# A change to a kernel

A Trainium2 kernel in raw Bass. Each change is traced through the code before it is run; then its result is given, and at the end why.

## The inputs

From the reference program:

~~~python
kernel_name = 'mk_cond_resid_d4_seqx_r8_8d15ba'
~~~

The reference program's inputs, by name, type and shape:

~~~text
x: float32 [128, 32, 128]
cond_1024: float32 [128, 128]
L0_cond_W_f: float32 [128, 128]
L0_cond_b_f: float32 [128]
L0_cond_W_i: float32 [128, 128]
L0_cond_b_i: float32 [128]
L0_cond_W_h: float32 [128, 128]
L0_cond_b_h: float32 [128]
L1_cond_W_router: float32 [8, 256]
L1_cond_router_bias: float32 [8]
L1_cond_s_w1: float32 [2, 256, 128]
L1_cond_s_w3: float32 [2, 256, 128]
L1_cond_s_w2: float32 [2, 128, 256]
L1_cond_r_w1: float32 [8, 128, 128]
L1_cond_r_w2: float32 [8, 128, 128]
L2_cond_weight: float32 [128, 128]
L3_cond_base_layer: float32 [128, 128]
L3_cond_w1: float32 [128, 128]
L3_cond_b1: float32 [128]
L3_cond_w2: float32 [128, 2048]
L3_cond_b2: float32 [2048]
L3_cond_ln_g: float32 [128]
L3_cond_ln_b: float32 [128]
~~~

## The kernel

This version passes the check below. Parts that the changes do not touch are left out, as marked.

~~~python
from contextlib import ExitStack
import concourse.bass as bass
from concourse import mybir
F32 = mybir.dt.float32
F32R = mybir.dt.float32r
BF16 = mybir.dt.bfloat16
ALU = mybir.AluOpType
ACT = mybir.ActivationFunctionType
AX_X = mybir.AxisListType.X
P = 128
B, S = 128, 32
N = B * S
NE, NS = 8, 4
RANK = 8
EPS = 1e-8
LN_EPS = 1e-5
GATE_EPS = 1e-9
BIG = 1e30
BANK = 512
TILES = ((0, 512), (512, 1024), (1536, 1024), (2560, 1024), (3584, 512))
NT = len(TILES)
T = 1024
TB = T // S
PAD = S + 1
NK = NS + NE
LAG = 3
NTT = N // P
GP = B // 16
V_BF, V_BI, V_BH, V_LNG, V_LNB, V_B1, V_B2 = 0, 1, 2, 3, 4, 5, 6
V_COLS = V_B2 + 2 * RANK
AHEAD = 3
UP, SIDE, XUP, XDOWN, DOWN = 0, NS, 2 * NS, 2 * NS + NE, 2 * NS + 2 * NE
SPLIT_BLOCKS = 2 * NS + NE
SPLITS = ((), (5, 6, 7, 8, 9, 10), (4, 5, 6, 7, 8, 9, 10),
          (2, 3, 4, 5, 6, 7, 8, 9, 10), (4, 5, 6, 7, 8, 9, 10))
SPLIT_LIST = [(t, k) for t in range(len(TILES)) for k in SPLITS[t]]
W1C = (3 * NS + 2 * NE) * P
WARM = 7
WARM_AE, WARM_H, WARM_XA = 5, 3, 5
LATE = 3
GATES_AT = (3, 2, 2, 2, 2)
MOD_AT, RANK_AT, LAST_AT = (4, 4, 4, 4, 4), (6, 6, 6, 6, 7), (8, 8, 8, 8, 9)
SIGMOID_AT = (9, 9, 9, 9, 9)
INITIAL_AT, SCALING_AT, ADD_AT, WEIGH_AT, HIDDEN_AT = (
    (3, 1, 1, 1, 1), (4, 2, 2, 2, 2), (5, 3, 3, 3, 3), (5, 4, 4, 4, 4), (6, 6, 6, 6, 6))
ROUND_X0_AT, SPLIT_X0_AT = (6, 6, 6, 6, 6), (8, 8, 8, 8, 8)
ROUND_X1_AT, SPLIT_X1_AT = (8, 8, 8, 8, 8), (9, 9, 9, 9, 9)
XBT_AT = 8
C1_AT = 1
USES = ["f0", "i0", "c0", "f1", "i1", "ae", "xb", "logits0"]
for _t in range(NT):
    for _k in range(NK):
        if _k == GATES_AT[_t]:
            USES.append(f"gates{_t}")
        if _t > 0 or _k >= NS:
            USES.append(f"z{_t}.{_k}")
        if _k < NS:
            USES.append(f"g{_t}.{_k}")
        if _t == 0 and _k == C1_AT:
# ... lines 60 to 71 left out
PAIRS = 3
PLACE = {name: (i % PAIRS, i // PAIRS) for i, name in enumerate(USES)}
UP_BANK, SIDE_BANK = slice(0, BANK), slice(BANK, 2 * BANK)
def build(nc, xT, w0, w1, w2, w3, cond, condT, wr, vec, rbias, outT, gates_dram):
    with ExitStack() as ctx:
        def sb(name, shape, dt=F32):
            return ctx.enter_context(nc.sbuf_tensor(name, shape, dt))
        def sem(name):
            return ctx.enter_context(nc.semaphore(name))
        X = sb("X", [P, N])
        xs_hi = [sb(f"xs_hi{i}", [P, T], F32R) for i in range(2)]
        xs_lo = [sb(f"xs_lo{i}", [P, T], F32R) for i in range(2)]
        w1_hi = sb("w1_hi", [P, SPLIT_BLOCKS * P], F32R)
        w1_lo = sb("w1_lo", [P, SPLIT_BLOCKS * P], F32R)
# ... lines 86 to 106 left out
        w3_sb = sb("w3_sb", [P, P + 2 * P * RANK])
        XA = sb("XA", [P, T])
        XBT = sb("XBT", [P, T])
# ... lines 110 to 119 left out
        BT = P // S
# ... lines 121 to 128 left out
        hT = sb("hT", [P, B])
# ... lines 130 to 138 left out
        w1_raw = post[:, 0:SPLIT_BLOCKS * P]
        XB = X[:, TILES[LATE][0]:TILES[LATE][0] + T]
        gate_rows = [g_rows[:, e, :] for e in range(5)] + [w3_sb[:, P + i * T:P + (i + 1) * T] for i in range(2)]
        ROWS = len(gate_rows)
# ... lines 143 to 156 left out
            def steps(self, padded):
                return padded.rearrange("p (b s) -> p b s", s=PAD)[:, :, 1:PAD]
# ... lines 159 to 170 left out
        pair = [ctx.enter_context(nc.psum_tensor(f"pair{i}", [P, T], F32)) for i in range(PAIRS)]
        acc = ctx.enter_context(nc.psum_tensor("acc", [P, T], F32))
# ... lines 173 to 178 left out
        blank_ready = sem("blank_ready")
        const_step, ident_ready, tile_mask = sem("const_step"), sem("ident_ready"), sem("tile_mask")
        scan_consts, own_ready, seeded = sem("scan_consts"), sem("own_ready"), sem("seeded")
        filled = [sem(f"pair_filled{i}") for i in range(PAIRS)]
        up_filled, up_drained = sem("up_filled"), sem("up_drained")
        drained = [sem(f"pair_drained{i}") for i in range(PAIRS)]
        fourth_ready, cl_full, cl_spread = sem("fourth_ready"), sem("cl_full"), sem("cl_spread")
        ln_stats, ln_var, ln_log, ln_rs, ln_out = (sem(f"ln{i}") for i in range(5))
        ae_scaled, h_full, h_biased, h_erf = (sem(n) for n in ("ae_scaled", "h_full", "h_biased", "h_erf"))
        xa_full, xa_read = sem("xa_full"), sem("xa_read")
        mod_in, d_full, d_log, d_ready, w2_ready = (
            sem("mod_in"), sem("d_full"), sem("d_log"), sem("d_ready"), sem("w2_ready"))
        gate_sum, log_sum, recip_sum = sem("gate_sum"), sem("log_sum"), sem("recip_sum")
        f_normed, f_padded, info = sem("f_normed"), sem("f_padded"), sem("info")
        init_scan, x_initial, scaling = sem("init_scan"), sem("x_initial"), sem("scaling")
        weighed, hidden, x1_ready = sem("weighed"), sem("hidden"), sem("x1_ready")
        x1_hi, x1_lo = sem("x1_hi"), sem("x1_lo")
        w1_rounded, w1_split = sem("w1_rounded"), sem("w1_split")
        route_step, gates_made = sem("route_step"), sem("gates_made")
        gates_out, gated = sem("gates_out"), sem("gated")
        gates_in = [sem(f"gates_in{e}") for e in range(NE)]
        chunk_done = sem("chunk_done")
        hid_hi, hid_lo = sem("hid_hi"), sem("hid_lo")
        h_added = sem("h_added")
        x0_rounded, x0_split = sem("x0_rounded"), sem("x0_split")
        w0_rounded, w0_split, wd_rounded, wd_split = (
            sem("w0_rounded"), sem("w0_split"), sem("wd_rounded"), sem("wd_split"))
# ... lines 206 to 210 left out
        END = NT - 1
        END_N = TILES[END][1]
        END_PIECES = [(h, slice(h * END_N // 2, (h + 1) * END_N // 2)) for h in range(2)]
        def at(h):
            return slice(h * BANK, h * BANK + END_N // 2)
        def tile(buf, t):
            c0, n = TILES[t]
            return buf[:, c0:c0 + n]
        def by_batch(ap):
            return ap.rearrange("p (b s) -> p b s", s=S)
        def per_batch(tab, c0, n):
            return tab[:, c0 // S:(c0 + n) // S].unsqueeze(2).to_broadcast([P, n // S, S])
        def w1_of(i):
            return w1_hi[:, i * P:(i + 1) * P], w1_lo[:, i * P:(i + 1) * P]
        def w1_third(i):
            return slice(i * NE * P, (i + 1) * NE * P)
        def wait_filled(eng, name):
            s, n = PLACE[name]
            eng.wait_ge(filled[s], n + 1)
            return pair[s], drained[s]
        def wait_drained(eng, name):
            s, n = PLACE[name]
            eng.wait_ge(drained[s], n + 1)
        def take_pair(pe, name):
            s, n = PLACE[name]
            if n > 0:
                pe.wait_ge(drained[s], n)
            return pair[s], filled[s]
        def split_count(t, k):
            return SPLIT_LIST.index((t, k)) + 1
        def wait_x1(eng, t):
            if t < 2:
                eng.wait_ge(x1_ready, t + 1)
            else:
                eng.wait_ge(h_added, 16 * (t - 1))
        block = ctx.enter_context(nc.Block())
        @block.sync
        def _(sp):
            sp.dma_start(w0_sb[:, :], w0).then_inc(w0_in, 16)
            sp.dma_start(condT_sb[:, :], condT).then_inc(small_in, 16)
            sp.dma_start(wr_sb[:, :], wr).then_inc(small_in, 16)
            sp.dma_start(w2_sb[:, :], w2).then_inc(w2_in, 16)
            sp.dma_start(cond_sb[:, :], cond).then_inc(cond_in, 16)
            sp.dma_start(tile(X, 1), tile(xT, 1)).then_inc(x_in[1], 16)
            sp.dma_start(w3_sb[:, :], w3).then_inc(w3_in, 16)
            sp.dma_start(w1_raw[:, w1_third(0)], w1[:, w1_third(0)]).then_inc(w1_in[0], 16)
            sp.dma_start(wd_sb[:, :], w1[:, XDOWN * P:W1C]).then_inc(wd_in, 16)
            sp.dma_start(w1_raw[:, w1_third(1)], w1[:, w1_third(1)]).then_inc(w1_in[1], 16)
            for t in range(2, NT):
                if t != LATE:
                    sp.dma_start(tile(X, t), tile(xT, t)).then_inc(x_in[t], 16)
            for t in range(NT):
                c0, n = TILES[t]
                at = gates_dram[NE * c0:NE * (c0 + n)]
                wait_drained(sp, f"gates{t}")
                sp.dma_start(at.rearrange("(r c) -> r c", c=P), gates_T[0:routes[t].w, :]).then_inc(gates_out, 16)
                sp.wait_ge(gates_out, 16 * (t + 1))
                for e in range(NE):
                    row = t * NE + e
                    if e >= AHEAD:
                        sp.wait_ge(gated, row - AHEAD + 1)
                    elif t > 0:
                        sp.wait_ge(gated, t * NE)
                    if t == 0 and row == 5:
                        sp.wait_ge(xa_full, 1)
                    if t == 0 and row == 6:
                        wait_filled(sp, "xb")
                    sp.dma_start(gate_rows[row % ROWS][:, 0:n], at[e * n:(e + 1) * n].partition_broadcast(P)).then_inc(
                        gates_in[e], 16)
                if t == 0:
                    wait_filled(sp, "xbT")
                    sp.dma_start(tile(X, LATE), tile(xT, LATE)).then_inc(x_in[LATE], 16)
                if t > 0:
                    wait_drained(sp, f"last{t - 1}")
                    sp.dma_start(tile(outT, t - 1), tile(X, t - 1)).then_inc(y_out, 16)
            for h, c in END_PIECES:
                sp.wait_ge(end_y, h + 1)
                sp.dma_start(tile(outT, END)[:, c], tile(X, END)[:, c]).then_inc(y_out, 16)
            sp.wait_ge(y_out, 16 * (NT + 1))
        @block.gpsimd
        def _(pool):
            pool.dma_start(rb_sb[:, :], rbias.partition_broadcast(P)).then_inc(rbias_in, 16)
            nc.gpsimd.memset(eps_c[:, 0:1], EPS).then_inc(const_step, 1)
            nc.gpsimd.memset(eps_c[:, 1:2], LN_EPS).then_inc(const_step, 1)
            nc.gpsimd.memset(ident[:, :], 0.0).then_inc(const_step, 1)
            pool.wait_ge(const_step, 3)
            nc.gpsimd.affine_select(out=ident[:, :], in_=ident[:, :], compare_op=ALU.not_equal, fill=1.0,
                                    base=0, pattern=[[-1, P]], channel_multiplier=1).then_inc(ident_ready, 1)
            nc.gpsimd.memset(of_tile[:, :], 1.0).then_inc(tile_mask, 1)
            pool.wait_ge(tile_mask, 1)
            nc.gpsimd.affine_select(out=of_tile[:, :], in_=of_tile[:, :], compare_op=ALU.is_ge, fill=0.0,
                                    base=0, pattern=[[-BT, NTT]], channel_multiplier=1).then_inc(tile_mask, 1)
            pool.wait_ge(tile_mask, 2)
            nc.gpsimd.affine_select(out=of_tile[:, :], in_=of_tile[:, :], compare_op=ALU.is_ge, fill=0.0,
                                    base=BT - 1, pattern=[[BT, NTT]], channel_multiplier=-1).then_inc(tile_mask, 1)
            def seed(t):
                l, b0 = layer0[t], TILES[t][0] // S
                nc.gpsimd.tensor_copy(l.seeds.rearrange("p (b s) -> p b s", s=PAD)[:, :, 0:1],
                                      condT_sb[:, b0:b0 + l.nb].unsqueeze(2)).then_inc(seeded, 1)
# ... lines 310 to 312 left out
            nc.gpsimd.memset(mask_H[:, :], 1.0).then_inc(scan_consts, 1)
            pool.wait_ge(scan_consts, 4)
            pool.wait_ge(small_in, 16 * 2)
            seed(0)
            nc.gpsimd.memset(ones_R[:, :].rearrange("p (b s) -> p b s", s=PAD)[:, :, 0:1], 1.0).then_inc(scan_consts, 1)
# ... lines 318 to 320 left out
            for e in range(NE):
                nc.gpsimd.memset(rank_e[:, e:e + 1], float(NE - e)).then_inc(scan_consts, 1)
            pool.wait_ge(scan_consts, 8)
            seed(1)
            nc.gpsimd.memset(own[:, :, :], 1.0).then_inc(own_ready, 1)
            pool.wait_ge(own_ready, 1)
            nc.gpsimd.affine_select(out=own[:, :, :], in_=own[:, :, :], compare_op=ALU.is_ge, fill=0.0,
                                    base=0, pattern=[[-RANK, 16], [0, S]], channel_multiplier=1).then_inc(own_ready, 1)
            pool.wait_ge(own_ready, 2)
            nc.gpsimd.affine_select(out=own[:, :, :], in_=own[:, :, :], compare_op=ALU.is_ge, fill=0.0,
                                    base=RANK - 1, pattern=[[RANK, 16], [0, S]],
                                    channel_multiplier=-1).then_inc(own_ready, 1)
            def add_hidden(t):
                pool.wait_ge(x_initial, t + 1)
                pool.wait_ge(hidden, t + 1)
                pool.dma_start(tile(X, t), layer0[t].F, accum_op=ALU.add).then_inc(h_added, 16)
            pool.wait_ge(wd_rounded, 2)
            pool.dma_start(wd_lo[:, :], wd_sb[:, :], accum_op=ALU.add).then_inc(wd_split, 16)
            for t in range(1, NT):
                if t + 1 < NT:
                    pool.wait_ge(init_scan, t + 1)
                    seed(t + 1)
                    add_hidden(t + 1)
        @block.scalar
        def _(a):
            a.dma_start(tile(X, 0), tile(xT, 0)).then_inc(x_in[0], 16)
# ... lines 347 to 349 left out
            a.wait_ge(const_step, 2)
            def gates(t, between=None):
                l = layer0[t]
                if t >= 2:
                    wait_x1(a, t - 1)
                ps, read = wait_filled(a, f"f{t}")
                nc.scalar.activation(l.F, ps[:, 0:l.n], ACT.Sigmoid, bias=vec_sb[:, V_BF:V_BF + 1]).then_inc(read, 1)
                if between is not None:
                    between()
                ps, read = wait_filled(a, f"i{t}")
                nc.scalar.activation(l.G[:, 0:l.n], ps[:, 0:l.n], ACT.Sigmoid,
                                     bias=vec_sb[:, V_BI:V_BI + 1]).then_inc(read, 1)
            def reciprocal(t):
                l = layer0[t]
# ... lines 364 to 367 left out
            def add_eps(t):
                l = layer0[t]
                a.wait_ge(f_normed, t + 1)
                nc.scalar.activation(l.steps(l.fp), l.steps(l.fp), ACT.Identity,
                                     bias=eps_c[:, 0:1]).then_inc(f_padded, 1)
            def scores(t):
                ps, read = wait_filled(a, f"logits{t}")
                nc.scalar.activation(routes[t].flat_S, ps[:, 0:routes[t].w], ACT.Sigmoid).then_inc(read, 1)
            def store_gates(t):
                ps, read = wait_filled(a, f"gates{t}")
                if t > 0:
                    a.wait_ge(gates_out, 16 * t)
                nc.scalar.copy(gates_T[0:routes[t].w, :], ps[0:routes[t].w, 0:P]).then_inc(read, 1)
            def activate(t, k):
                n = TILES[t][1]
                if t == 0 and k < NS:
                    a.wait_ge(up_filled, k + 1)
                    ps = pair[PLACE[f"g0.{k}"][0]][:, UP_BANK]
                    nc.scalar.activation(act[:, k, 0:n], ps, ACT.Silu).then_inc(up_drained, 1)
                    return
                ps, read = wait_filled(a, f"z{t}.{k}")
                old = (t, k - 4) if k >= 4 else (t - 1, k + NK - 4)
                if old[0] >= 1 and old[1] in SPLITS[old[0]]:
                    a.wait_ge(hid_lo, split_count(*old))
                elif old[0] >= 0:
                    a.wait_ge(chunk_done, old[0] * NK + old[1] + 1)
                nc.scalar.activation(act[:, k % 4, 0:n], ps[:, 0:n], ACT.Silu if k < NS else ACT.Gelu).then_inc(read, 1)
            def round_hidden(t, k):
                n = TILES[t][1]
                if k < NS:
                    wait_drained(a, f"g{t}.{k}")
                else:
                    a.wait_ge(gated, t * NE + k - NS + 1)
                c = split_count(t, k)
                if c > LAG:
                    old = SPLIT_LIST[c - 1 - LAG]
                    a.wait_ge(chunk_done, old[0] * NK + old[1] + 1)
                i = (split_count(t, k) - 1) % LAG
                nc.scalar.copy(h_hi[:, i, 0:n], act[:, k % 4, 0:n]).then_inc(hid_hi, 1)
            def round_first_input(t):
                a.wait_ge(x_in[t], 16)
                if t > 2:
                    wait_filled(a, f"c{t - 1}")
                nc.scalar.copy(x0_hi[:, 0:TILES[t][1]], tile(X, t)).then_inc(x0_rounded, 1)
            def round_input(t):
                wait_x1(a, t)
                if t >= 3:
                    wait_filled(a, f"z{t - 2}.{NK - 1}")
                nc.scalar.copy(xs_hi[t % 2][:, 0:TILES[t][1]], tile(X, t)).then_inc(x1_hi, 1)
            def round_w1(i):
                a.wait_ge(w1_in[i], 16)
                nc.scalar.copy(w1_hi[:, w1_third(i)], w1_raw[:, w1_third(i)]).then_inc(w1_rounded, 1)
            def scale_cond():
                ps, _ = wait_filled(a, "ae")
                nc.scalar.activation(aeT[:, :], ps[:, 0:B], ACT.Identity, bias=vec_sb[:, V_LNB:V_LNB + 1],
                                     scale=vec_sb[:, V_LNG:V_LNG + 1]).then_inc(ae_scaled, 1)
            def hidden_erf():
                a.wait_ge(h_full, 1)
                ps = pair[PLACE["ae"][0]][:, BANK:BANK + B]
                nc.scalar.activation(h_z, ps, ACT.Identity, bias=vec_sb[:, V_B1:V_B1 + 1]).then_inc(h_biased, 1)
                a.wait_ge(h_biased, 1)
                nc.scalar.activation(h_e, h_z, ACT.Erf, scale=0.5 ** 0.5).then_inc(h_erf, 1)
            def generated(ps, dst, col):
                for r in range(RANK):
                    done = nc.scalar.activation(dst.rearrange("p (b r) -> p r b", r=RANK)[:, r, :],
                                                ps[:, r * B:(r + 1) * B], ACT.Identity, scale=0.5,
                                                bias=vec_sb[:, col + r:col + r + 1])
                return done
            def output(t):
                n = TILES[t][1]
                ps, read = wait_filled(a, f"last{t}")
                nc.scalar.copy(tile(X, t), ps[:, 0:n]).then_inc(read, 1)
            gates(0)
            a.preload_act_table_set("natural_log_exp_and_others")
# ... lines 442 to 444 left out
            a.wait_ge(d_full, 1)
            nc.scalar.activation(dT[:, :], d_ps, ACT.Ln, bias=eps_c[:, 0:1]).then_inc(d_log, 1)
            a.wait_ge(ln_log, 1)
            nc.scalar.activation(rs[:, 1:2], rs[:, 0:1], ACT.Exp, scale=-0.5).then_inc(ln_rs, 1)
            a.wait_ge(d_log, 1)
            nc.scalar.activation(dT[:, :], dT[:, :], ACT.Exp, scale=-0.5).then_inc(d_ready, 1)
            add_eps(0)
            a.preload_act_table_set("sigmoid_and_others")
            scale_cond()
            gates(1, hidden_erf)
            ps, read = wait_filled(a, "xb")
            generated(ps, XB, V_B2 + RANK).then_inc(read, 1)
            scores(0)
            nc.scalar.copy(w0_hi[:, :], w0_sb[:, :]).then_inc(w0_rounded, 1)
            for t in range(NT):
                if t + 1 < NT:
                    a.preload_act_table_set("natural_log_exp_and_others")
                    reciprocal(t + 1)
                a.preload_act_table_set("silu_and_others")
                for k in range(NS):
                    if k == GATES_AT[t]:
                        store_gates(t)
                    activate(t, k)
                    if t == 0 and k == 1:
                        a.wait_ge(xa_full, 1)
                        generated(acc, XA[:, :], V_B2).then_inc(xa_read, 1)
                    if k - 1 in SPLITS[t]:
                        round_hidden(t, k - 1)
                    if k == (2 if t == 0 else 1) and t + 1 < NT:
                        add_eps(t + 1)
                a.preload_act_table_set("gelu_and_others")
                for k in range(NS, NK):
                    activate(t, k)
                    if k - 1 in SPLITS[t]:
                        round_hidden(t, k - 1)
                    if k == ROUND_X0_AT[t] and t + 2 < NT:
                        round_first_input(t + 2)
                    if t == 0:
                        if k == XBT_AT:
                            ps, read = wait_filled(a, "xbT")
                            nc.scalar.copy(XBT[:, :], ps[:, :]).then_inc(read, 1)
                        if k in (7, 8):
                            round_w1(k - 7)
# ... lines 488 to 506 left out
        def _(v):
            nc.vector.memset(blank, 0.0).then_inc(blank_ready, 1)
            v.wait_ge(ident_ready, 1)
            nc.vector.tensor_reduce(fourth[:, :], ident[:, :].rearrange("p (t q) -> p q t", q=BT), AX_X,
                                    ALU.add).then_inc(fourth_ready, 1)
            v.wait_ge(fourth_ready, 1)
            nc.vector.tensor_copy(quarter[:, :, :],
# ... lines 514 to 532 left out
            def candidate(t):
                l = layer0[t]
                ps, read = wait_filled(v, f"c{t}")
                wait_drained(v, f"i{t}")
                nc.vector.scalar_tensor_tensor(out=l.C, in0=ps[:, 0:l.n], scalar=vec_sb[:, V_BH:V_BH + 1],
                                               in1=l.G[:, 0:l.n], op0=ALU.add, op1=ALU.mult).then_inc(read, 1)
            def normalise(t):
                normalise_forget(t)
                normalise_input(t)
            def normalise_forget(t):
                l = layer0[t]
                v.wait_ge(recip_sum, t + 1)
                nc.vector.tensor_tensor(l.steps(l.fp), by_batch(l.F), by_batch(l.Sum[:, 0:l.n]),
                                        ALU.mult).then_inc(f_normed, 1)
            def normalise_input(t):
                l = layer0[t]
                wait_drained(v, f"c{t}")
                nc.vector.tensor_tensor(l.C, l.C, l.Sum[:, 0:l.n], ALU.mult).then_inc(info, 1)
            def scan_initial(t):
                l = layer0[t]
                v.wait_ge(f_padded, t + 1)
                v.wait_ge(seeded, t + 1)
                v.wait_ge(info, t + 1)
                nc.vector.tensor_tensor_scan(l.Sum, l.fp, l.seeds, 0.0, ALU.mult, ALU.add).then_inc(init_scan, 1)
            def scan_scaling(t):
                l = layer0[t]
                nc.vector.tensor_tensor_scan(l.G[:, ::-1], l.fp[:, ::-1], l.ones[:, ::-1], 1.0, ALU.mult,
                                             ALU.add).then_inc(scaling, 1)
            def add_initial(t):
                l = layer0[t]
                v.wait_ge(init_scan, t + 1)
                nc.vector.tensor_tensor(by_batch(tile(X, t)), by_batch(tile(X, t)), l.steps(l.Sum),
                                        ALU.add).then_inc(x_initial, 1)
            def weigh(t):
                l = layer0[t]
                v.wait_ge(scaling, t + 1)
                nc.vector.tensor_tensor(by_batch(l.C), by_batch(l.C), l.steps(l.G), ALU.mult).then_inc(weighed, 1)
            def accumulate(t):
                l = layer0[t]
                v.wait_ge(weighed, t + 1)
                nc.vector.tensor_tensor_scan(l.F, l.mask, l.C, 0.0, ALU.mult, ALU.add).then_inc(hidden, 1)
            def first_residual(t):
                l = layer0[t]
                v.wait_ge(hidden, t + 1)
                v.wait_ge(x_initial, t + 1)
                nc.vector.tensor_tensor(tile(X, t), tile(X, t), l.F, ALU.add).then_inc(x1_ready, 1)
            def split_input(t):
                n = TILES[t][1]
                v.wait_ge(x1_hi, t)
                nc.vector.tensor_tensor(xs_lo[t % 2][:, 0:n], tile(X, t), xs_hi[t % 2][:, 0:n].bitcast(F32),
                                        ALU.subtract).then_inc(x1_lo, 1)
            def split_w1(i):
                v.wait_ge(w1_rounded, i + 1)
                c = w1_third(i)
                nc.vector.tensor_tensor(w1_lo[:, c], w1_raw[:, c], w1_hi[:, c].bitcast(F32),
                                        ALU.subtract).then_inc(w1_split, 1)
            steps = [0]
            def link(ins):
                beside(ins)
                v.wait_ge(route_step, steps[0])
            def beside(ins):
                steps[0] += 1
                ins.then_inc(route_step, 1)
            def over_e(r, m):
                return m.unsqueeze(2).to_broadcast([P, r.nt, NE])
            def each_t(r, m):
                return m.unsqueeze(1).to_broadcast([P, r.nt, NE])
# ... lines 600 to 605 left out
            def route_first(t):
                r = routes[t]
                wait_drained(v, f"logits{t}")
                link(nc.vector.tensor_tensor(r.SEL, r.S, each_t(r, rb_sb[:, :]), ALU.add))
                best(r, r.OH1, r.red[:, 0, :], r.red[:, 1, :])
            def route_second(t):
                r = routes[t]
                link(nc.vector.scalar_tensor_tensor(out=r.SEL, in0=r.OH1, scalar=-BIG, in1=r.SEL,
                                                    op0=ALU.mult, op1=ALU.add))
                best(r, r.OH2, r.red[:, 2, :], r.red[:, 3, :])
            def route_gates(t):
                r = routes[t]
                total, share, half = r.red[:, 4, :], r.red[:, 5, :], r.red[:, 0, :]
                link(nc.vector.tensor_tensor(r.OH1, r.OH1, r.OH2, ALU.add))
                link(nc.vector.tensor_tensor(r.TMP, r.S, r.OH1, ALU.mult))
                link(nc.vector.tensor_reduce(total, r.TMP, AX_X, ALU.add))
                beside(nc.vector.tensor_scalar(half, total, GATE_EPS, 0.5, ALU.is_le, ALU.mult))
                link(nc.vector.tensor_scalar(share, total, GATE_EPS, None, ALU.add))
                link(nc.vector.reciprocal(share, share))
                link(nc.vector.scalar_tensor_tensor(out=share, in0=total, scalar=GATE_EPS, in1=share,
                                                    op0=ALU.is_gt, op1=ALU.mult))
                beside(nc.vector.tensor_tensor(r.TMP, r.TMP, over_e(r, share), ALU.mult))
                link(nc.vector.tensor_tensor(r.OH1, r.OH1, over_e(r, half), ALU.mult))
                if t > 0:
                    wait_filled(v, f"gates{t - 1}")
                nc.vector.tensor_tensor(r.out, r.TMP, r.OH1, ALU.add).then_inc(gates_made, 1)
            def multiply(t, k):
                n = TILES[t][1]
                if t == 0 and k < NS:
                    v.wait_ge(up_drained, k + 1)
                    ps, read = wait_filled(v, f"g0.{k}")
                    nc.vector.scalar_tensor_tensor(out=act[:, k, 0:n], in0=ps[:, SIDE_BANK], scalar=0.5,
                                                   in1=act[:, k, 0:n], op0=ALU.mult, op1=ALU.mult).then_inc(read, 1)
                    return
                wait_drained(v, f"z{t}.{k}")
                h = act[:, k % 4, 0:n]
                if k >= NS:
                    e = k - NS
                    v.wait_ge(gates_in[e], 16 * (t + 1))
                    nc.vector.tensor_tensor(h, h, gate_rows[(t * NE + e) % ROWS][:, 0:n], ALU.mult).then_inc(gated, 1)
                    return
                ps, read = wait_filled(v, f"g{t}.{k}")
                nc.vector.scalar_tensor_tensor(out=h, in0=ps[:, 0:n], scalar=0.5, in1=h, op0=ALU.mult,
                                               op1=ALU.mult).then_inc(read, 1)
            def split_hidden(t, k):
                n = TILES[t][1]
                c = split_count(t, k)
                i = (c - 1) % LAG
                v.wait_ge(hid_hi, c)
                nc.vector.tensor_tensor(h_lo[:, i, 0:n], act[:, k % 4, 0:n], h_hi[:, i, 0:n].bitcast(F32),
                                        ALU.subtract).then_inc(hid_lo, 1)
            def split_first_input(t):
                n = TILES[t][1]
                v.wait_ge(x0_rounded, t - 1)
                nc.vector.tensor_tensor(x0_lo[:, 0:n], tile(X, t), x0_hi[:, 0:n].bitcast(F32),
                                        ALU.subtract).then_inc(x0_split, 1)
# ... lines 662 to 668 left out
            def modulate(t):
                c0, n = TILES[t]
                v.wait_ge(x2_ready, t + 1)
                nc.vector.tensor_tensor(by_batch(xm[:, 0:n]), by_batch(tile(X, t)), per_batch(ysT, c0, n),
                                        ALU.mult).then_inc(xm_ready, 1)
# ... lines 674 to 682 left out
            def mask_rank(t):
                n = TILES[t][1]
                if t == 0:
                    v.wait_ge(own_ready, 3)
                else:
                    wait_filled(v, f"last{t - 1}")
                ps, read = wait_filled(v, f"rank{t}")
                nc.vector.tensor_tensor(um[:, 0:n].rearrange("p (g n) -> p g n", n=BANK),
                                        ps[:, 0:n].rearrange("p (g n) -> p g n", n=BANK),
                                        own[:, :, :].rearrange("p b s -> p (b s)").unsqueeze(1)
                                        .to_broadcast([P, n // BANK, BANK]), ALU.mult).then_inc(read, 1)
            modulation()
            sum_gates(0)
# ... lines 696 to 711 left out
            nc.vector.scalar_tensor_tensor(out=hT[:, :], in0=h_e, scalar=1.0, in1=h_z, op0=ALU.add,
                                           op1=ALU.mult).then_inc(wait_filled(v, "ae")[1], 1)
            weigh(0)
            accumulate(0)
            first_residual(0)
            sum_gates(1)
            v.wait_ge(rbias_in, 16)
            route_first(0)
            route_second(0)
            route_gates(0)
            normalise_forget(1)
            for t in range(NT):
                more = t + 1 < NT
                if t > 0 and more:
                    normalise(t + 1)
                for k in range(NK):
                    if t > 0 and k == MOD_AT[t] + 1:
                        third_residual(t - 1)
                    if t > 0 and k == RANK_AT[t] + 1:
                        mask_rank(t - 1)
                    multiply(t, k)
                    if k - 1 in SPLITS[t]:
                        split_hidden(t, k - 1)
                    if t == 0 and k == 2:
                        v.wait_ge(w0_rounded, 1)
                        nc.vector.tensor_tensor(w0_lo[:, :], w0_sb[:, :], w0_hi[:, :].bitcast(F32),
                                                ALU.subtract).then_inc(w0_split, 1)
                    if t > 0:
                        if k == 0:
                            second_residual(t - 1)
                        if k == 1:
# ... lines 743 to 764 left out
                        if k == SIGMOID_AT[t]:
                            route_first(t + 1)
                            if t + 2 < NT:
                                sum_gates(t + 2)
                            route_second(t + 1)
                        if k == SIGMOID_AT[t] + 1 and t + 2 < NT:
                            candidate(t + 2)
                        if k == SIGMOID_AT[t] + 2:
                            route_gates(t + 1)
                    if t == 0 and k in (9, 10):
                        split_w1(k - 9)
            c0, n = TILES[END]
            for h, c in END_PIECES:
                p0, pn = c0 + c.start, c.stop - c.start
                v.wait_ge(chunk_done, NT * NK)
                wait_filled(v, f"last{END - 1}")
                nc.vector.scalar_tensor_tensor(out=tile(X, END)[:, c], in0=acc[:, c], scalar=0.25, in1=tile(X, END)[:, c],
                                               op0=ALU.mult, op1=ALU.add).then_inc(end_x2, 1)
                v.wait_ge(end_x2, h + 1)
                nc.vector.tensor_tensor(by_batch(xm[:, c]), by_batch(tile(X, END)[:, c]), per_batch(ysT, p0, pn),
                                        ALU.mult).then_inc(end_xm, 1)
            ps = pair[PLACE[f"mod{END}"][0]]
            for h, c in END_PIECES:
# ... lines 788 to 791 left out
                v.wait_ge(end_mul, h + 1)
                nc.vector.tensor_tensor(tile(X, END)[:, c], tile(X, END)[:, c], xm[:, c], ALU.add).then_inc(end_x3, 1)
            ps = pair[PLACE[f"rank{END}"][0]]
            for h, c in END_PIECES:
# ... lines 796 to 799 left out
        def _(pe):
            def pieces(n):
                return [slice(i, i + BANK) for i in range(0, n, BANK)]
            def split_product(ps, w_hi, w_lo, x_hi, x_lo, n, first=True, last=True, before_lo=None):
                for w, x in ((w_hi, x_hi), (w_lo, x_hi), (w_hi, x_lo)):
                    if x is x_lo and before_lo is not None:
                        before_lo()
                    for c in pieces(n):
                        mm = nc.tensor.matmul(ps[:, c], w, x[:, c], start=first and w is w_hi and x is x_hi,
                                              stop=last and x is x_lo)
                return mm
            def whole_product(ps, w, x, n, first=True, last=True):
                for c in pieces(n):
                    mm = nc.tensor.matmul(ps[:, c], w, x[:, c], start=first, stop=last)
                return mm
            def project(t, m):
                ps, full = take_pair(pe, f"{'fic'[m]}{t}")
                pe.wait_ge(x_in[t], 16)
                c = slice(m * P, (m + 1) * P)
                if t < 2:
                    whole_product(ps, w0_sb[:, c], tile(X, t), TILES[t][1]).then_inc(full, 1)
                else:
                    pe.wait_ge(w0_split, 1)
                    pe.wait_ge(x0_split, t - 1)
                    split_product(ps, w0_hi[:, c], w0_lo[:, c], x0_hi, x0_lo, TILES[t][1]).then_inc(full, 1)
            def logits(t):
                r = routes[t]
                t0 = TILES[t][0] // P
                ps, full = take_pair(pe, f"logits{t}")
                nc.tensor.matmul(ps[:, 0:r.w], quarter[:, :, :].rearrange("p q s -> p (q s)"),
                                 cl_sb[:, t0:t0 + r.nt, :].rearrange("p t e -> p (t e)"), start=True, stop=False)
                wait_x1(pe, t)
                for i in range(r.nt):
                    mm = nc.tensor.matmul(ps[:, i * NE:(i + 1) * NE], X[:, (t0 + i) * P:(t0 + i + 1) * P],
                                          wr_sb[:, 0:NE], start=False, stop=(i == r.nt - 1))
                mm.then_inc(full, 1)
            def raw_of(i):
                return w1_raw[:, i * P:(i + 1) * P]
            def fill(t, k):
                n = TILES[t][1]
                up, side = (UP + k if k < NS else XUP + k - NS), SIDE + k
                if t == 0 and k < NS:
                    ps, full = take_pair(pe, f"g0.{k}")
                    if k == 0:
                        pe.wait_ge(w1_in[0], 16)
                    whole_product(ps[:, UP_BANK], raw_of(up), tile(X, 0), n).then_inc(up_filled, 1)
                    whole_product(ps[:, SIDE_BANK], raw_of(side), tile(X, 0), n).then_inc(full, 1)
                    return
                ps, full = take_pair(pe, f"z{t}.{k}")
                if t == 0:
                    if k == NS:
                        pe.wait_ge(w1_in[1], 16)
                    whole_product(ps, raw_of(up), tile(X, 0), n).then_inc(full, 1)
                else:
                    if k == 0:
                        pe.wait_ge(x1_hi, t)
                        pe.wait_ge(w1_split, 1)
                    if t == 1 and k == NS:
                        pe.wait_ge(w1_split, 2)
                    split_product(ps, *w1_of(up), xs_hi[t % 2], xs_lo[t % 2], n,
                                  before_lo=(lambda: pe.wait_ge(x1_lo, t)) if k == 0 else None).then_inc(full, 1)
                if k >= NS:
                    return
                ps, full = take_pair(pe, f"g{t}.{k}")
                split_product(ps, *w1_of(side), xs_hi[t % 2], xs_lo[t % 2], n).then_inc(full, 1)
            def collect(t, k, half=None):
                n = TILES[t][1]
                first, last = k == 0, k == NK - 1
                if k < NS:
                    wait_drained(pe, f"g{t}.{k}")
                else:
                    pe.wait_ge(gated, t * NE + k - NS + 1)
                i = NE + k if k < NS else k - NS
                if k not in SPLITS[t]:
                    mm = whole_product(acc, wd_sb[:, i * P:(i + 1) * P], act[:, k % 4, :], n, first, last)
                else:
                    count, w = split_count(t, k), slice(i * P, (i + 1) * P)
                    i = (count - 1) % LAG
                    pe.wait_ge(hid_hi, count)
                    if count == 1:
                        pe.wait_ge(wd_rounded, 1)
                        pe.wait_ge(wd_split, 16)
                    mm = split_product(acc, wd_hi[:, w], wd_lo[:, w], h_hi[:, i, :], h_lo[:, i, :], n, first, last,
                                       before_lo=lambda: pe.wait_ge(hid_lo, split_count(t, k)))
                mm.then_inc(chunk_done, 1)
            def transpose_gates(t):
                r = routes[t]
                ps, full = take_pair(pe, f"gates{t}")
                pe.wait_ge(gates_made, t + 1)
                nc.tensor.transpose(ps[0:r.w, 0:P], r.by_e, ident[:, :]).then_inc(full, 1)
            def modulated(t):
                n = TILES[t][1]
                ps, full = take_pair(pe, f"mod{t}")
                pe.wait_ge(xm_ready, t + 1)
                whole_product(ps, w2_sb[:, 0:P], xm, n).then_inc(full, 1)
            def grouped(ps, w, x, c0, n, first=True, last=True):
                for c in pieces(n):
                    g = (c0 + c.start) // BANK
                    mm = nc.tensor.matmul(ps[:, c], w[:, g * P:(g + 1) * P], x[:, c], start=first, stop=last)
                return mm
            def rank_products(t):
                c0, n = TILES[t]
                ps, full = take_pair(pe, f"rank{t}")
                if t == 0:
                    pe.wait_ge(xa_read, 1)
                pe.wait_ge(x3_ready, t + 1)
                grouped(ps, XA, tile(X, t), c0, n).then_inc(full, 1)
            def last_products(t):
                c0, n = TILES[t]
                ps, full = take_pair(pe, f"last{t}")
                if t == 0:
                    pe.wait_ge(w2_ready, 1)
                    wait_drained(pe, "xbT")
                whole_product(ps, w2_sb[:, P:2 * P], tile(X, t), n, last=False)
                wait_drained(pe, f"rank{t}")
                grouped(ps, XBT, um, c0, n, first=False).then_inc(full, 1)
            def generate(i, ps, full):
                for r in range(RANK):
                    c = P + (i * RANK + r) * P
                    mm = nc.tensor.matmul(ps[:, r * B:(r + 1) * B], w3_sb[:, c:c + P], hT[:, :], start=True, stop=True)
                mm.then_inc(full, 1)
            def keep_warm(count):
                for i in range(count):
                    nc.tensor.matmul(acc[:, NE:BANK], blank[:, 0:P], blank[:, NE:BANK], start=True, stop=True)
            pe.wait_ge(blank_ready, 1)
            for i in range(WARM):
                nc.tensor.matmul(acc[:, 0:BANK], blank[:, 0:P], blank[:, :], start=True, stop=True)
            pe.wait_ge(w0_in, 16)
            for m in range(3):
                project(0, m)
            pe.wait_ge(small_in, 16 * 2)
            nc.tensor.matmul(cl_ps, condT_sb[:, :], wr_sb[:, NE:2 * NE], start=True, stop=True).then_inc(cl_full, 1)
            pe.wait_ge(mod_in, 3)
            nc.tensor.matmul(d_ps, wsq[:, :], ysq[:, :], start=True, stop=True).then_inc(d_full, 1)
            for m in range(2):
                project(1, m)
# ... lines 936 to 939 left out
            ps, full = take_pair(pe, "ae")
            nc.tensor.transpose(ps[:, 0:P], xn[:, :], ident[:, :]).then_inc(full, 1)
            keep_warm(WARM_H)
            pe.wait_ge(ae_scaled, 1)
            pe.wait_ge(w3_in, 16)
            nc.tensor.matmul(ps[:, BANK:BANK + B], w3_sb[:, 0:P], aeT[:, :], start=True, stop=True).then_inc(h_full, 1)
            keep_warm(WARM_XA)
            wait_drained(pe, "ae")
            pe.wait_ge(d_ready, 1)
            ps, full = take_pair(pe, "xb")
            generate(1, ps, full)
            generate(0, acc, xa_full)
            logits(0)
            for t in range(NT):
                for k in range(NK):
                    if k == GATES_AT[t]:
                        transpose_gates(t)
                    fill(t, k)
                    if t == 0 and k == C1_AT:
                        project(1, 2)
                    if k == 0:
                        if t > 0:
                            for i in range(NK - LAG, NK):
                                collect(t - 1, i)
                    if k >= LAG:
                        if k == LAG and t == 0:
                            pe.wait_ge(xa_read, 1)
                        if k == LAG and t > 0:
                            pe.wait_ge(x2_ready, t)
                        if t == 0 and k == LAG:
                            pe.wait_ge(wd_in, 16)
                        collect(t, k - LAG)
                    if t == 0:
                        if k == XBT_AT:
                            wait_drained(pe, "xb")
                            ps, full = take_pair(pe, "xbT")
                            for g in range(GP):
                                mm = nc.tensor.transpose(ps[:, g * P:(g + 1) * P], XB[:, g * P:(g + 1) * P], ident[:, :])
                            mm.then_inc(full, 1)
                    else:
                        if k == MOD_AT[t]:
                            modulated(t - 1)
                        if k == RANK_AT[t]:
                            rank_products(t - 1)
# ... lines 984 to 998 left out
            for h, c in END_PIECES:
                pe.wait_ge(end_xm, h + 1)
                nc.tensor.matmul(ps[:, at(h)], w2_sb[:, 0:P], xm[:, c], start=True, stop=True).then_inc(end_mod, 1)
            ps, _ = take_pair(pe, f"rank{END}")
            for h, c in END_PIECES:
                pe.wait_ge(end_x3, h + 1)
                nc.tensor.matmul(ps[:, at(h)], XA[:, g], tile(X, END)[:, c], start=True, stop=True).then_inc(end_rank, 1)
            ps, _ = take_pair(pe, f"last{END}")
            for h, c in END_PIECES:
                nc.tensor.matmul(ps[:, at(h)], w2_sb[:, P:2 * P], tile(X, END)[:, c], start=True, stop=False)
                pe.wait_ge(end_um, h + 1)
                nc.tensor.matmul(ps[:, at(h)], XBT[:, g], um[:, c], start=False, stop=True).then_inc(end_last, 1)
def kernel(x, cond_1024, L0_cond_W_f, L0_cond_b_f, L0_cond_W_i, L0_cond_b_i, L0_cond_W_h, L0_cond_b_h,
           L1_cond_W_router, L1_cond_router_bias, L1_cond_s_w1, L1_cond_s_w3, L1_cond_s_w2, L1_cond_r_w1,
# ... lines 1013 to 1017 left out
    def a(v):
        return np.asarray(v)
    def blocks(w):
        return [w[i].T for i in range(w.shape[0])]
# ... lines 1022 to 1041 left out
    args = [nc.dram_tensor(name, v.shape, mybir.dt.from_np(v.dtype), kind="ExternalInput").ap()
            for name, v in arrays.items()]
    out = nc.dram_tensor("outT", (P, N), F32, kind="ExternalOutput").ap()
    gates_dram = nc.dram_tensor("gates_dram", (NE * N,), F32, kind="Internal").ap()
# ... lines 1046 to 1049 left out
~~~

## The check

Each version is built for the chip and then run in the instruction-level simulator with its race detector on. The run must end, and the outputs must be finite and agree with the reference within bounds. A version can fail by a data race, a semaphore race, a deadlock, NaN or inf, wrong values, a read of memory that it has not written, or a refusal by the build. The simulator fills memory that was never written with NaN and refuses most reads of bytes that still belong to an earlier tile. The race detector takes semaphore waits and drains, with what follows from them, as order. Queue order serves between TensorE's matmuls and transposes, except in the row-tile case below; on another engine it does not order a compute instruction's write after an earlier compute instruction's read, whatever the distance. It also counts as data races, when nothing orders them, two engines on one PSUM bank and 32-partition quadrant, reads included; two matmuls from different row tiles of one tiling mode into one bank and quadrant; and two Pool instructions in which different Q7 cores both read or both write the same 16 partitions, the cores being counted from each operand's start partition. A wait on an engine's compute instruction covers its earlier compute instructions. Most reads of SBUF or PSUM bytes last written under another tensor's name are refused, padding included.

## Change 1, to the kernel above

~~~diff
--- before.py
+++ after.py
@@ -36,7 +36,7 @@
 SPLIT_LIST = [(t, k) for t in range(len(TILES)) for k in SPLITS[t]]
 W1C = (3 * NS + 2 * NE) * P
 WARM = 7
-WARM_AE, WARM_H, WARM_XA = 5, 3, 5
+WARM_AE, WARM_H, WARM_XA = 5, 1, 1
 LATE = 3
 GATES_AT = (3, 2, 2, 2, 2)
 MOD_AT, RANK_AT, LAST_AT = (4, 4, 4, 4, 4), (6, 6, 6, 6, 7), (8, 8, 8, 8, 9)
@@ -334,6 +334,9 @@
                 pool.wait_ge(x_initial, t + 1)
                 pool.wait_ge(hidden, t + 1)
                 pool.dma_start(tile(X, t), layer0[t].F, accum_op=ALU.add).then_inc(h_added, 16)
+            for i in range(2):
+                pool.wait_ge(w1_rounded, 2 * (i + 1))
+                pool.dma_start(w1_lo[:, w1_third(i)], w1_raw[:, w1_third(i)], accum_op=ALU.add).then_inc(w1_split, 16)
             pool.wait_ge(wd_rounded, 2)
             pool.dma_start(wd_lo[:, :], wd_sb[:, :], accum_op=ALU.add).then_inc(wd_split, 16)
             for t in range(1, NT):
@@ -417,6 +420,7 @@
             def round_w1(i):
                 a.wait_ge(w1_in[i], 16)
                 nc.scalar.copy(w1_hi[:, w1_third(i)], w1_raw[:, w1_third(i)]).then_inc(w1_rounded, 1)
+                nc.scalar.mul(w1_lo[:, w1_third(i)], w1_raw[:, w1_third(i)], -1.0).then_inc(w1_rounded, 1)
             def scale_cond():
                 ps, _ = wait_filled(a, "ae")
                 nc.scalar.activation(aeT[:, :], ps[:, 0:B], ACT.Identity, bias=vec_sb[:, V_LNB:V_LNB + 1],
@@ -451,7 +455,8 @@
             add_eps(0)
             a.preload_act_table_set("sigmoid_and_others")
             scale_cond()
-            gates(1, hidden_erf)
+            hidden_erf()
+            gates(1)
             ps, read = wait_filled(a, "xb")
             generated(ps, XB, V_B2 + RANK).then_inc(read, 1)
             scores(0)
@@ -470,7 +475,7 @@
                         generated(acc, XA[:, :], V_B2).then_inc(xa_read, 1)
                     if k - 1 in SPLITS[t]:
                         round_hidden(t, k - 1)
-                    if k == (2 if t == 0 else 1) and t + 1 < NT:
+                    if k == (1 if t == 0 else 1) and t + 1 < NT:
                         add_eps(t + 1)
                 a.preload_act_table_set("gelu_and_others")
                 for k in range(NS, NK):
@@ -581,11 +586,6 @@
                 v.wait_ge(x1_hi, t)
                 nc.vector.tensor_tensor(xs_lo[t % 2][:, 0:n], tile(X, t), xs_hi[t % 2][:, 0:n].bitcast(F32),
                                         ALU.subtract).then_inc(x1_lo, 1)
-            def split_w1(i):
-                v.wait_ge(w1_rounded, i + 1)
-                c = w1_third(i)
-                nc.vector.tensor_tensor(w1_lo[:, c], w1_raw[:, c], w1_hi[:, c].bitcast(F32),
-                                        ALU.subtract).then_inc(w1_split, 1)
             steps = [0]
             def link(ins):
                 beside(ins)
@@ -719,7 +719,6 @@
             route_first(0)
             route_second(0)
             route_gates(0)
-            normalise_forget(1)
             for t in range(NT):
                 more = t + 1 < NT
                 if t > 0 and more:
@@ -730,6 +729,8 @@
                     if t > 0 and k == RANK_AT[t] + 1:
                         mask_rank(t - 1)
                     multiply(t, k)
+                    if t == 0 and k == 0:
+                        normalise_forget(1)
                     if k - 1 in SPLITS[t]:
                         split_hidden(t, k - 1)
                     if t == 0 and k == 2:
@@ -771,8 +772,6 @@
                             candidate(t + 2)
                         if k == SIGMOID_AT[t] + 2:
                             route_gates(t + 1)
-                    if t == 0 and k in (9, 10):
-                        split_w1(k - 9)
             c0, n = TILES[END]
             for h, c in END_PIECES:
                 p0, pn = c0 + c.start, c.stop - c.start
@@ -853,9 +852,9 @@
                 else:
                     if k == 0:
                         pe.wait_ge(x1_hi, t)
-                        pe.wait_ge(w1_split, 1)
+                        pe.wait_ge(w1_split, 16)
                     if t == 1 and k == NS:
-                        pe.wait_ge(w1_split, 2)
+                        pe.wait_ge(w1_split, 32)
                     split_product(ps, *w1_of(up), xs_hi[t % 2], xs_lo[t % 2], n,
                                   before_lo=(lambda: pe.wait_ge(x1_lo, t)) if k == 0 else None).then_inc(full, 1)
                 if k >= NS:
~~~

### Trace

1. The hunks in diff order.
   - `WARM_H, WARM_XA` become 1, 1: fewer matmuls into `acc[:, NE:BANK]`.
   - Pool gains two accumulating DMAs, `w1_raw` third i into `w1_lo` third i, each `.then_inc(w1_split, 16)`, placed before the wd DMA.
   - `round_w1` gains `nc.scalar.mul(w1_lo[...], w1_raw[...], -1.0)` and a second `w1_rounded` increment.
   - `hidden_erf()` runs before `gates(1)` instead of inside it.
   - `add_eps(1)` moves from k == 2 to k == 1.
   - `split_w1` and its calls at k = 9, 10 go.
   - `normalise_forget(1)` moves behind `multiply(0, 0)`.
   - PE waits on `w1_split` become 16 and 32.

2. Warm matmuls. Each has start=True, stop=True on columns NE to BANK of `acc`. Nothing waits on them, and `generate(0, acc, xa_full)` later restarts its own groups. With fewer of them no semaphore count changes. This part is about the PE clock only.

3. `hidden_erf` before `gates(1)`: could ACT wait for something that `gates(1)` must produce? It waits `h_full`. PE reaches that after `project(1, 0)`, `project(1, 1)`, the "ae" transpose, `ae_scaled` and `w3_in`.
   - PLACE gives f0, i0, c0 on pairs 0, 1, 2 and f1, i1, ae on pairs 0, 1, 2.
   - f1 and i1 need the drains of f0 and i0, both from `gates(0)`. ae needs the drain of c0, from the vector engine's `candidate(0)`.
   - `xb` on pair 0 needs f1 drained, but PE issues it after `h_full`.
   - ACT's `scale_cond()` precedes `hidden_erf()`, so `ae_scaled` is available.
   No cycle appears. Erf is listed in the sigmoid table set, and `sigmoid_and_others` is loaded.

4. Moving `normalise_forget(1)` and `add_eps(1)`. ACT at t = 0 runs `reciprocal(1)` and then `activate(0, 0)`, which raises `up_drained` to 1. The vector engine's `multiply(0, 0)` waits `up_drained >= 1` and g0.0, then `normalise_forget(1)` waits `recip_sum >= 2`. ACT's `add_eps(1)` at k = 1 waits `f_normed >= 2`. That needs g0.0, `activate(0, 0)` and `reciprocal(1)`, all earlier than this point. The reciprocal body is partly left out, but its call order is printed. `normalise_forget` touches `l.fp`, `l.F` and `l.Sum`, not `act[:, 0]`, so the new neighbour is not in conflict.

5. New arithmetic. ACT writes `w1_hi` = rounded raw and `w1_lo` = the rounded negative of raw, since `w1_lo` is F32R. The DMA adds raw, giving raw minus the rounded value. This is the same quantity that `split_w1` formed, provided rounding is symmetric in sign. Accumulating and casting DMAs must be issued from GpSimd according to the Trainium skill's "DMA: Bandwidth & Descriptors" page, and these are. The destination bytes were written by `scalar.mul` under the name `w1_lo` before the add.

6. `w1_rounded` counts. ACT increments twice per call: 1, 2 at k = 7 and 3, 4 at k = 8. Pool waits 2 and then 4. All increments come from one engine's FIFO, and a wait for 2 covers copy 0 and mul 0. Third 0 is complete before its DMA. The matching waiter for `i + 1` was removed with `split_w1`.

7. Could Pool block? Seeds 0 and 1 are issued before these waits. `seed(2)` is needed at t = 1, and `round_w1(1)` runs at t = 0, k = 8 with no dependence on Pool work placed after it. `wd_split` is first needed at `collect(1, 5)`. The queue progresses.

8. Who may overwrite `w1_raw` while the DMA reads it? `w1_raw` is a view of `post`, and other views of `post` fall in left-out lines. The vector engine no longer reads it. A view of third 0 first written after `chunk_done` 12 would be covered by PE's wait at `fill(1, 0)` only if that wait proves the DMA of third 0 complete. A view of third 1 would need an event after `fill(1, 4)`, such as rank0. The layout cannot be decided from the printed lines, so it stays open and the verdict does not rest on it.

9. `w1_split` counts. Before the change, the vector engine incremented by one in its own order, so value 1 could only mean third 0. Now two DMAs share the semaphore:
   - i = 0: `pool.wait_ge(w1_rounded, 2)`, DMA A, +16.
   - i = 1: `pool.wait_ge(w1_rounded, 4)`, DMA B, +16.
   PE at `fill(1, 0)` runs `pe.wait_ge(w1_split, 16)` and at `fill(1, NS)` runs `pe.wait_ge(w1_split, 32)`.
   Is B held until A has landed? Pool has no wait on `w1_split` between them. ACT's `round_w1(1)` waits only `w1_in[1]` for its input. Its preceding `activate(0, 8)` may wait on earlier collects, but PE has consumed no `w1_split` value by then, since the first such wait is at t = 1. No route exists from A's completion to B's issue.

10. Does the shared queue close it? The same DMA page says that SWDGE's 16 engines finish independently, that completion is not ordered between DMAs, and that two DMAs in flight on one semaphore can satisfy an intermediate threshold together. With A at 10 and B at 6 the semaphore reads 16 while six engines' shares of third 0 still hold the negated weights. Thus the increments of A and of B together can meet the wait for 16. PE would then read `w1_lo` third 0 in the second product of `fill(1, 0)`, unordered with A's write.

11. Is the pattern elsewhere harmless? `small_in` is waited only at its total, 32. `gates_out` is waited on after each store. `w1_in` and `x_in` are separate semaphores, and each `gates_in[e]` is raised again only behind sync's wait on `gated`. For `h_added`, the add for tile 3 needs `hidden >= 4`. That needs `gates(3)`, whose `wait_x1(a, 2)` waits `h_added >= 16`. Every such stream is ordered by a visible wait or read only at its total, while `w1_split` has neither.

12. Weighing. The moved gates, the normalisation and the rounded counts close. The overlay in `post` is undecided. The wait `w1_split >= 16` with two unordered +16 DMAs holds on the printed lines and exists structurally, even if timing usually completes A first. The forecast is a semaphore race on `w1_split`, with the related data race on `w1_lo` behind it.

Verdict before the run: it fails with a semaphore race (chance of passing: 17 in 100).

### Result

The version failed with a semaphore race.

~~~text
SemaphoreRace: PE (I-1536) waits for semaphore $164 w1_split >= 16, which can be met by Pool (I-215) (incremented it to 16) and also by Pool (I-217) (incremented it to 32): on hardware the wait may pass after either.
~~~

## Trying a fix

Steps 9 and 10 found this: I-215 and I-217 are Pool's two adds, either able to meet PE I-1536's `w1_split >= 16`. PE needs the total, 32, at `fill(1, 0)`; unlike a Pool wait, that also orders the third 1 read of `w1_raw` before work after `chunk_done` 12.

~~~diff
--- before.py
+++ after.py
@@ -853,6 +853,4 @@
                     if k == 0:
                         pe.wait_ge(x1_hi, t)
-                        pe.wait_ge(w1_split, 16)
-                    if t == 1 and k == NS:
                         pe.wait_ge(w1_split, 32)
                     split_product(ps, *w1_of(up), xs_hi[t % 2], xs_lo[t % 2], n,
~~~

A wait for 32 needs both full increments, so no other increment can stand in and both thirds of `w1_lo` have landed before PE reads them. Pool's adds need only `w1_rounded` 4 from t = 0, so no cycle arises. The later wait was redundant and goes. The remaining risk is the unseen layout of `post` and of `h_z`: a writer there without an order after Pool's reads would show as a data race. A pass is the likelier outcome. Chance of passing: 82 in 100.

The patched version passed the check.

The run confirms that the wait for 32 settles `w1_split`; the patched version was not run on a chip. It cures the fault but over-orders: `fill(1, 0)` now also waits for third 1 of `w1_lo`, first read at `fill(1, 4)`, and that overlap goes. "PE needs the total" is false: third 0 alone suffices there. `h_z` is no operand of Pool's adds. The argument from `post` rests on left-out views, and no run tested it alone.

## Why change 1 failed

The rule comes from completion: an intermediate count on a semaphore that two unordered DMAs raise identifies neither. `pool.wait_ge(w1_rounded, 2 * (i + 1))` counts ScalarE's copies and negations, not a landed transfer. The removed `split_w1` shared one semaphore too, but one engine's compute instructions raised it in order.

A chip can be harmed. The Trainium skill's page "DMA: Bandwidth & Descriptors" reports stale reads seen on trn2 when two DMAs in flight shared one semaphore. Here PE could take negated weights from `w1_lo` with no error raised. Nothing here was run on a chip.

The trace in hindsight. Steps 9 and 10 decided it. Step 11 holds: `16 * (t - 1)` gives 16 for tile 2, and `hidden >= 4` stands behind it. Step 4 leaned on the partly left-out `reciprocal`, and step 8 left the views of `post` open. The patched version passed with the same DMA reads of `w1_raw`, but its wait for 32 at `fill(1, 0)` also orders the read of third 1 before work behind `chunk_done` 12. Its pass therefore does not show whether the views would conflict without that order. The data race on `w1_lo` that step 12 named cannot arise in it, because PE waits for both DMAs before it reads either third.

To carry over. When a compute engine's split work moves to DMAs that keep one shared semaphore, check every wait below the total: unless the later DMA is ordered after the completion of the DMAs that the wait counts, or after the wait itself, that count does not identify which transfer landed.
